# A change to a kernel

A Trainium2 kernel in raw Bass. Each change is traced through the code before it is run; then its result is given, and at the end why.

## The inputs

From the reference program:

~~~python
kernel_name = 'mk_adaln_ffn_d2_seqx_r8_0a114b'
~~~

The reference program's inputs, by name, type and shape:

~~~text
x: float32 [32, 32, 256]
cond_2048: float32 [32, 256]
L0_cond_b: float32 [256]
L0_ffn_attn_norm_w: float32 [256]
L0_ffn_q_w: float32 [2048, 256]
L0_ffn_k_w: float32 [512, 256]
L0_ffn_v_w: float32 [512, 256]
L0_ffn_o_w: float32 [256, 2048]
L0_ffn_q_norm_w: float32 [128]
L0_ffn_k_norm_w: float32 [128]
L0_ffn_ffn_norm_w: float32 [256]
L0_ffn_gate_w: float32 [8, 256]
L0_ffn_wg: float32 [8, 176, 256]
L0_ffn_wu: float32 [8, 176, 256]
L0_ffn_wd: float32 [8, 256, 176]
L1_cond_ada_w: float32 [256, 1536]
L1_cond_ada_b: float32 [1536]
L1_cond_qkv_w: float32 [256, 6144]
L1_cond_qkv_b: float32 [6144]
L1_cond_out_w: float32 [2048, 256]
L1_cond_out_b: float32 [256]
L1_cond_ffn_w1: float32 [256, 1024]
L1_cond_ffn_b1: float32 [1024]
L1_cond_ffn_w2: float32 [1024, 256]
L1_cond_ffn_b2: float32 [256]
L1_ffn_A: float32 [8, 64, 256]
L1_ffn_B: float32 [8, 256, 64]
L1_ffn_Wr: float32 [8, 256]
L1_ffn_br: float32 [8]
~~~

## The kernel

This version passes the check below. Parts that the changes do not touch are left out, as marked.

~~~python
from contextlib import ExitStack
import numpy as np
import concourse.bass as bass
from concourse import mybir
ALU = mybir.AluOpType
ACT = mybir.ActivationFunctionType
F32 = mybir.dt.float32
U32 = mybir.dt.uint32
F32R = mybir.dt.float32r
AX_X = mybir.AxisListType.X
P = 128
D = 256
DH = 128
DK = D // P
BATCH, SEQ = 32, 32
TOK = BATCH * SEQ
TILES = TOK // P
BT = P // SEQ
HQ, HKV = 16, 4
REP = HQ // HKV
BANK = 512
CHUNKS = TOK // BANK
CB = BANK // SEQ
CT = BANK // P
QKV0 = 2 * HKV * DH + HQ * DH
NPROJ = QKV0 // BANK
NE, INTER = 8, 176
EI = NE * INTER
MI = EI // P
GROUPS = HQ // 4
MLP = 4 * D
MM = MLP // P
RANK = 64
ER = NE * RANK
MR = ER // P
NADA = 6 * DK
# ... lines 37 to 41 left out
SS = 3
# ... lines 43 to 55 left out
def build_program(nc, x_tok, x_T, cond_T, cols, consts, rope_w, w_qkv0, w_o0, w_gate0, w_moe, w_ada,
                  w_attn1, w_ffn1, w_lora, w_r, out):
    with ExitStack() as ctx:
        def sb(name, shape, dt=F32):
            return ctx.enter_context(nc.sbuf_tensor(name, shape, dt))
        def sem(name):
            return ctx.enter_context(nc.semaphore(name))
# ... lines 63 to 68 left out
        ada = sb("ada", [P, NADA, BATCH])
        xT = sb("xT", [P, DK, TOK])
        yT = sb("yT", [P, DK, TOK])
        act_hi = sb("act_hi", [P, DK, TOK], F32R)
        act_lo = sb("act_lo", [P, DK, TOK], F32R)
        hid = sb("hid", [P, TILES, D])
        xres = sb("xres", [P, TILES, D])
# ... lines 76 to 82 left out
        bd = sb("bd", [P, 2, 16, BT, SEQ])
# ... lines 84 to 88 left out
        stat = sb("stat", [P, 48])
        half = sb("half", [P, HQ])
        ssq = sb("ssq", [P, 2, HKV + HQ])
# ... lines 92 to 96 left out
        bst = sb("bst", [P, TILES, 8])
        ps = ctx.enter_context(nc.psum_tensor("ps", [P, 8, BANK], F32))
        comb_dram = nc.dram_tensor("comb_dram", [2, NE, TOK], F32, kind="Internal").ap()
        def c_(name, k=0, n=1):
            return col[:, COLS[name][0] + k:COLS[name][0] + k + n]
# ... lines 102 to 117 left out
        NQK = QKV0 - BANK
        NR = 5
        diag = work[:, 0:SEQ * P].rearrange("p (k n) -> p k n", k=SEQ)
        raw_, qr, kn, r2, qkT, v0_ = carve([NR * BANK, NQK, BANK, BANK, NQK, 2 * BANK])
# ... lines 122 to 134 left out
        mt = zx[:, 2 * D:4 * D].rearrange("p (r n) -> p r n", r=2)
        x2s = qT1.rearrange("p (t n) -> p t n", t=TILES)
        z2 = kT1.rearrange("p (t n) -> p t n", t=TILES)
        g32 = v1_[:, 0:2 * BANK].rearrange("p (r n) -> p r n", r=2)
# ... lines 139 to 141 left out
        w_hi2 = w_hi[:].rearrange("p s k n -> p (s k) n")
        w_lo2 = w_lo[:].rearrange("p s k n -> p (s k) n")
        def flat(ap):
            return ap.rearrange("p a b -> p (a b)")
        def f32(ap):
            return ap.bitcast(F32)
        def batches(ap, n):
            return ap.rearrange("p (b l) -> p b l", b=n)
        def over(ap, n):
            return ap.unsqueeze(len(ap.shape)).broadcast_to([*ap.shape, n])
        def rep(ap, n):
            return ap.unsqueeze(1).broadcast_to([ap.shape[0], n, ap.shape[1]])
        ld_x = sem("ld_x")
        ld_cols = sem("ld_cols")
# ... lines 156 to 166 left out
        s_out1 = sem("out1")
# ... lines 168 to 172 left out
        s_hm_used = sem("hm_used")
        s_slice_lo = sem("slice_lo")
# ... lines 175 to 180 left out
        s_squares = sem("squares")
# ... lines 182 to 185 left out
        s_ada_mm = sem("ada_mm")
        s_bd_zero = sem("bd_zero")
        s_frstd = sem("frstd")
        s_lnst = sem("lnst")
        s_lrstd = sem("lrstd")
        s_ln2st = sem("ln2st")
        s_l2rstd = sem("l2rstd")
        s_diag = sem("diag")
# ... lines 194 to 197 left out
        s_v0_ready = sem("v0_ready")
        s_raw_ready = sem("raw_ready")
        s_s0 = sem("s0")
        s_qkT_in_psum = sem("qkT_in_psum")
        s_qkT_copied = sem("qkT_copied")
        s_pv0_copied = sem("pv0_copied")
        s_y1 = sem("y1")
# ... lines 205 to 218 left out
        s_pv1 = sem("pv1")
        s_pv1_hi = sem("pv1_hi")
        s_s1_shifted = sem("s1_shifted")
        s_e1 = sem("e1")
        s_x2T = sem("x2T")
        s_x2s_copied = sem("x2s_copied")
        s_ffn_up = sem("ffn_up")
        s_glo = sem("glo")
        s_gelu = sem("gelu")
        s_ffn_down = sem("ffn_down")
# ... lines 229 to 232 left out
        s_dve_chain = sem("dve_chain")
# ... lines 234 to 239 stand in the diff
        s_hnT = sem("hnT")
# ... lines 241 to 245 left out
        s_x1_ready = sem("x1_ready")
        s_z_ready = sem("z_ready")
        s_xn1_ready = sem("xn1_ready")
# ... lines 249 to 253 left out
        s_xn3_ready = sem("xn3_ready")
        s_bd1 = sem("bd1")
        s_ghi = sem("ghi")
# ... lines 257 to 259 left out
        s_wsel = sem("wsel")
# ... lines 261 to 273 stand in the diff
            return (s_out1, 4 * (u + 1)) if s == 3 else (s_proj1, 12 * u + 4 * (s + 1))
# ... lines 275 to 351 left out
        def _(pool):
            G = nc.gpsimd
            done = [0]
            def link(ins):
                done[0] += 1
                ins.then_inc(s_pool_chain, 1)
                pool.wait_ge(s_pool_chain, done[0])
            def inv_root(dst, src, n, scale, eps, done_sem):
                link(G.tensor_scalar(dst, src, scale, eps, ALU.mult, ALU.add))
                G.tensor_tensor(dst, dst, half[:, 0:n], ALU.pow).then_inc(done_sem, 1)
# ... lines 362 to 365 left out
            def slice_lo(n, f, parts):
                pool.wait_ge(s_slice_hi, n + 1)
# ... lines 368 to 373 stand in the diff
                pool.wait_ge(s_squares, (4 * QK + 1) * t + 1)
# ... lines 375 to 382 stand in the diff
                    dst = nrt[:, t % 2, a:a + n]
                    link(G.tensor_scalar(dst, ssq[:, t % 2, a:a + n], r, r, ALU.mult, ALU.mult))
                    link(G.tensor_scalar(dst, dst, 1.0 / DH, 1e-6, ALU.mult, ALU.add))
# ... lines 386 to 395 stand in the diff
            for f in range(MI):
# ... lines 397 to 411 stand in the diff
        def _(act):
            A = nc.scalar.activation
            squares = [0]
            def square(src, n, total):
                if squares[0] >= 3:
                    act.wait_ge(s_squares, squares[0] - 2)
                A(junk[:, squares[0] % 3, 0:n], src, ACT.Square, accum_out=total).then_inc(s_squares, 1)
                squares[0] += 1
# ... lines 420 to 423 left out
            def slice_hi(n, f, parts):
                uses = f // SS + 1 if n < MI else (MI - 1 - f % SS) // SS + 1 + f // SS + 1
                act.wait_ge(ld_slice[f % SS], 16 * uses)
                A(flat(strm_hi[:, f % SS, 0:parts, :]), raw_t[:, f % SS, 0:parts * P], ACT.Copy).then_inc(s_slice_hi, 1)
            act.wait_ge(ld_cols, 16)
# ... lines 429 to 435 stand in the diff
                act.wait_ge(s_ytok_T, t + 1)
                A(hid[:, t, :], ps[:, 7, 0:D], ACT.Copy).then_inc(s_ytok_copied, 1)
                square(ps[:, 7, 0:D], D, stat[:, t:t + 1])
# ... lines 439 to 445 stand in the diff
                        act.wait_ge(s_pv0, 4 * (t - 1))
                    A(v0[:, t % 2, :], src, ACT.Copy, scale=stat[:, 8 + t:9 + t]).then_inc(s_v0_ready, 1)
# ... lines 448 to 450 left out
                m = QK * t + k
# ... lines 452 to 466 stand in the diff
                for j in range(4):
# ... lines 468 to 509 left out
            def take_x1(t):
# ... lines 511 to 519 stand in the diff
                    if k < 8:
                        if k == 0 and u >= 1:
                            act.wait_ge(s_s1, u)
                        dst, b = (qT1, "bq") if k < 4 else (kT1, "bk")
                        h = k % 4
                        A(dst[:, h * BANK:(h + 1) * BANK], src, ACT.Identity,
                          bias=c_(b, 4 * j + h)).then_inc(s_q1_copied, 1)
                    else:
# ... lines 528 to 535 stand in the diff
                        act.wait_ge(s_out1, n - SS + 1)
                    A(flat(strm_hi[:, n % SS]), ps[:, 4 + n % 2, :], ACT.Identity,
# ... lines 538 to 554 stand in the diff
                        if WSLOTS <= i < NP1:
# ... lines 556 to 573 stand in the diff
                A(g32[:, n % 2, :], ps[:, 4 + n % 4, :], ACT.Gelu, bias=c_("b1", m)).then_inc(s_gelu, 1)
                if n >= 4 and n % 2 == 0 and SS + (n - 4) // 2 < MM:
                    f = SS + (n - 4) // 2
                    act.wait_ge(s_ffn_down, CHUNKS * (f - SS + 1) if f > SS + 1 else (3 if f == SS else 4))
                    slice_hi(MI + f, f, 4)
# ... lines 579 to 589 left out
        def _(dve):
            done = [0]
            V = nc.vector
            def link(ins):
                done[0] += 1
                ins.then_inc(s_dve_chain, 1)
# ... lines 596 to 626 stand in the diff
                V.tensor_tensor(tables[:, i, :], k_("cos" if i % 2 == 0 else "sin"), ropew[:, i, :],
                                ALU.mult).then_inc(s_tables_ready, 1)
            dve.wait_ge(s_ada_mm, 1)
            V.tensor_tensor(ada[:], ps[:, 4, 0:NADA * BATCH].rearrange("p (n b) -> p n b", n=NADA),
                            over(c_("adab", 0, NADA), BATCH), ALU.add).then_inc(s_ada_ready, 1)
# ... lines 632 to 639 stand in the diff
                    m = QK * t + k
# ... lines 641 to 654 stand in the diff
                    V.tensor_tensor(q4, s4, rep(tables[:, i, :], 4), ALU.mult)
# ... lines 656 to 669 left out
            def softmax0_head(t):
                dve.wait_ge(s_nrm_ready, 2 * t + 2)
                dve.wait_ge(s_s0, t + 1)
                V.tensor_tensor(sm_s[:], ps[:, 4, :].rearrange("p (h k) -> p h k", h=HQ),
                                over(nrm[:, t % 2, HKV:HKV + HQ], SEQ), ALU.mult).then_inc(s_s0_taken, 1)
                dve.wait_ge(s_s0_taken, t + 1)
# ... lines 676 to 682 stand in the diff
                        dve.wait_ge(s_bd_zero, 1)
                    softmax0_head(s - 1)
                    softmax_tail(s_e0, s, (s - 1) % 2, s_bd0, s_pv0, 4 * (s - 2) if s >= 3 else 0)
# ... lines 686 to 694 stand in the diff
                    dve.wait_ge(s_squares, (4 * QK + 1) * (s - 1) + 1)
                    V.tensor_tensor(hid[:, s - 1, :], ps[:, 7, 0:D], hid[:, s - 1, :], ALU.add).then_inc(s_hid_attn, 1)
# ... lines 697 to 744 left out
# ... lines 745 to 752 stand in the diff
                    dve.wait_ge(s_hm_ready, n)
                V.tensor_tensor(hu_, sg[:, n % 2, :], ps[:, 5 + 2 * (n % 2), :], ALU.mult).then_inc(s_hu_ready, 1)
                dve.wait_ge(s_hu_ready, n + 1)
                dve.wait_ge(ld_cb[m % SS], 32 * (m // SS + 1))
                if n >= 3:
                    dve.wait_ge(s_hm_used, n - 2)
# ... lines 759 to 787 stand in the diff
                    if t < a + CT:
                        dve.wait_ge(s_x1_ready, t // 2 + 1)
                        ln_stats(xres[:, t, :], t, s_lnst)
                    if a + 1 <= t <= a + CT:
# ... lines 792 to 794 left out
# ... lines 795 to 810 stand in the diff
                                           flat(f32(strm_hi[:, n % SS])), ALU.add, ALU.subtract).then_inc(s_pv1_lo, 1)
# ... lines 812 to 821 left out
            def gated(acc, gate, bias, c, m):
                s = slice(c * BANK, (c + 1) * BANK)
# ... lines 824 to 833 stand in the diff
                    if t < (c + 1) * CT:
                        dve.wait_ge(s_x2s_copied, t + 1)
                        ln_stats(x2s[:, t, :], t, s_ln2st)
                    if t > c * CT:
                        dve.wait_ge(s_l2rstd, t)
                        ln_apply(z2[:, t - 1, :], x2s[:, t - 1, :], t - 1, 40, s_z2_ready)
# ... lines 840 to 860 stand in the diff
                dve.wait_ge(s_gelu, n + 1)
                if n >= 4:
                    dve.wait_ge(s_ffn_down, n - 3)
                V.tensor_copy(w_hi2[:, n % 4, :], g32[:, n % 2, :]).then_inc(s_ghi, 1)
                dve.wait_ge(s_ghi, n + 1)
                V.tensor_tensor(w_lo2[:, n % 4, :], g32[:, n % 2, :], f32(w_hi2[:, n % 4, :]),
                                ALU.subtract).then_inc(s_glo, 1)
            dve.wait_ge(s_x2_ready, DK * CHUNKS)
            for c in range(CHUNKS):
                s = slice(c * BANK, (c + 1) * BANK)
                dve.wait_ge(s_ffn_down, NF - CHUNKS + 1 + c)
# ... lines 872 to 897 left out
        def _(pe):
# ... lines 899 to 901 left out
            def split_mm(dst, terms, start=True, stop=True):
                for i, (ah, al, bh, bl) in enumerate(terms):
                    mm(dst, ah, bh, start=start and i == 0, stop=False)
                    mm(dst, ah, bl, start=False, stop=False)
# ... lines 906 to 912 stand in the diff
                          stop=(delay == SEQ - 1))
# ... lines 914 to 920 left out
            def turn_y(t):
# ... lines 922 to 924 left out
                for m in range(DK):
                    last = nc.tensor.transpose(ps[:, 7, m * P:(m + 1) * P], yT[:, m, tokens(t)], ident)
# ... lines 927 to 952 stand in the diff
                pe.wait_ge(s_qkT_copied, QK * (t + 1))
                if t == 0:
                    pe.wait_ge(s_ada_ready, 1)
                if t >= 1:
# ... lines 957 to 964 stand in the diff
# ... lines 965 to 985 left out
            for s in range(TILES + 1):
# ... lines 987 to 989 left out
                if s >= 1:
                    if s == 1:
                        pe.wait_ge(ld_o0, 16)
# ... lines 993 to 1000 stand in the diff
            pe.wait_ge(s_qkT_copied, QK * TILES)
# ... lines 1002 to 1020 left out
            def halves(f, part, s):
# ... lines 1022 to 1028 stand in the diff
                if n < CHUNKS:
# ... lines 1030 to 1033 left out
                if n >= 2:
# ... lines 1035 to 1041 stand in the diff
                              raw_t[:, m % SS, 2 * D:3 * D], start=(m == 0 and t % 2 == 0), stop=(m == MI - 1),
# ... lines 1043 to 1056 left out
            def turn_z(t):
                pe.wait_ge(s_z_ready, t + 1)
                if t >= 2:
                    pe.wait_ge(s_xn1_ready, t - 1)
                    pe.wait_ge(s_xT1_copied, t - 1)
                for m in range(DK):
                    nc.tensor.transpose(ps[:, 4 + t % 2, m * P:(m + 1) * P], z[:, t % 2, m * P:(m + 1) * P], ident)
                for m in range(DK):
                    last = nc.tensor.transpose(ps[:, 6 + t % 2, m * P:(m + 1) * P], xres[:, t, m * P:(m + 1) * P], ident)
                last.then_inc(s_zT, 1)
            def proj1(u):
                j, c = divmod(u, CHUNKS)
# ... lines 1069 to 1074 stand in the diff
                    if k % 4 == 0:
# ... lines 1076 to 1085 left out
            def scores1(u):
                pe.wait_ge(s_q1_copied, 12 * u + 8)
                if u >= 1:
                    pe.wait_ge(s_s1_shifted, u)
                for h in range(4):
                    for t in range(CT):
                        for b in range(BT):
                            q = h * BANK + t * P + b * SEQ
                            k = 4 * h + t
                            last = mm(ps[b * SEQ:(b + 1) * SEQ, 2, k * SEQ:(k + 1) * SEQ], qT1[:, q:q + SEQ],
                                      kT1[:, q:q + SEQ], start=True, stop=True)
                last.then_inc(s_s1, 1)
            def pv1(u, h):
                n = 4 * u + h
                if h == 0:
                    pe.wait_ge(s_q1_copied, 12 * (u + 1))
                    pe.wait_ge(s_bd1, BT * (u + 1))
                if n >= 2:
                    pe.wait_ge(s_pv1_lo, n - 1)
                for t in range(CT):
                    last = mm(ps[:, 4 + n % 2, t * P:(t + 1) * P], v1[:, u % 2, t, h * DH:(h + 1) * DH],
                              bd[:, u % 2, 4 * h + t].rearrange("p b q -> p (b q)"), start=True, stop=True)
                last.then_inc(s_pv1, 1)
            def out1(u, h):
                n = 4 * u + h
                i = 4 * (u // CHUNKS) + 3
                w = i % WSLOTS
                pe.wait_ge(s_pv1_lo, n + 1)
                if h == 0:
                    pe.wait_ge(s_piece_lo, NPROJ + i + 1)
                    if u >= 1:
                        pe.wait_ge(s_acc1, DK * u)
                for m in range(DK):
                    at = (h % 2) * D + m * P
                    last = split_mm(ps[:, 6 + m, :], [(w_hi[:, w, h // 2, at:at + P], w_lo[:, w, h // 2, at:at + P],
# ... lines 1121 to 1135 stand in the diff
                    if t >= 2:
                        pe.wait_ge(s_x2s_copied, t - 1)
                    for m in range(DK):
                        last = nc.tensor.transpose(ps[:, 2 + t % 2, m * P:(m + 1) * P], xT[:, m, tokens(t)], ident)
                    last.then_inc(s_x2T, 1)
            def turn_z2(c):
                for t in range(c * CT, (c + 1) * CT):
# ... lines 1143 to 1145 left out
                    for m in range(DK):
                        last = nc.tensor.transpose(ps[:, t % 2, m * P:(m + 1) * P], z2[:, t, m * P:(m + 1) * P], ident)
                    last.then_inc(s_z2T, 1)
# ... lines 1149 to 1172 stand in the diff
                if c == 0:
# ... lines 1174 to 1187 left out
            for n in range(NF + 2):
# ... lines 1189 to 1196 stand in the diff
            def lora_up(n):
# ... lines 1198 to 1243 left out
        np.tile(causal, (BT, 1)), np.tile(np.arange(NE), (P, 1))], axis=1).astype(np.float32)
def kernel(**inputs):
# ... lines 1246 to 1253 left out
    cols = np.concatenate([
        _by_row(a["cond_2048"].T, DK).reshape(P, -1), _columns(a["L0_cond_b"]), _columns(a["L0_ffn_attn_norm_w"]),
# ... lines 1256 to 1262 stand in the diff
        return w.reshape(DK, P, n, P).transpose(2, 1, 0, 3).reshape(n, P, D)
# ... lines 1264 to 1292 left out
~~~

## The check

Each version is built for the chip and then run in the instruction-level simulator with its race detector on. The run must end, and the outputs must be finite and agree with the reference within bounds. A version can fail by a data race, a semaphore race, a deadlock, NaN or inf, wrong values, a read of memory that it has not written, or a refusal by the build. The simulator fills memory that was never written with NaN and refuses most reads of bytes that still belong to an earlier tile.

## Change 1, to the kernel above

~~~diff
--- before.py
+++ after.py
@@ -234,6 +234,9 @@
         s_yw_ready = sem("yw_ready")
         s_conv_step = sem("conv_step")
         s_conv_mm = sem("conv_mm")
+        s_tap11 = sem("tap11")
+        s_mod = sem("mod")
+        s_mod_hi = sem("mod_hi")
         s_tables_ready = sem("tables_ready")
         s_ada_ready = sem("ada_ready")
         s_bd0 = sem("bd0")
@@ -261,13 +264,26 @@
         s_hmk_ready = sem("hmk_ready")
         block = ctx.enter_context(nc.Block())
         QK = NPROJ - 1
+        QK_BANK = (2, 3, 0, 1, 2)
+        TAPS0 = SEQ // 2
         U = GROUPS * CHUNKS
         NP1 = 4 * GROUPS
         NM = CHUNKS * MI
         NF = CHUNKS * MM
         NL = CHUNKS * MR
         HD = DH // 2
+        MOE = [(m, c) for m in range(MI - 2) for c in range(CHUNKS)] + [
+            (MI - 2, 0), (MI - 1, 0), (MI - 2, 1), (MI - 1, 1)]
+        Z_BEHIND = (4, 6, 8, 10)
         FFN = [(0, 0), (1, 0), (0, 1), (1, 1)] + [(m, c) for m in range(2, MM) for c in range(CHUNKS)]
+        def tap(engine, c, m, delay):
+            src = batches(xT[:, m, c * BANK:(c + 1) * BANK], CB)
+            dst = batches(yT[:, m, c * BANK:(c + 1) * BANK], CB)
+            weight = c_("convw", m * SEQ + SEQ - 1 - delay)
+            if delay == 0:
+                return engine.tensor_scalar(dst, src, weight, c_("convb", m), ALU.mult, ALU.add)
+            return engine.scalar_tensor_tensor(dst[:, :, delay:SEQ], src[:, :, 0:SEQ - delay], weight,
+                                               dst[:, :, delay:SEQ], ALU.mult, ALU.add)
         def piece_free(i):
             j, s = divmod(i - WSLOTS, 4)
             u = CHUNKS * j + CHUNKS - 1
@@ -368,6 +384,8 @@
                 G.tensor_tensor(flat(strm_lo[:, f % SS, 0:parts, :]), raw_t[:, f % SS, 0:parts * P],
                                 flat(f32(strm_hi[:, f % SS, 0:parts, :])), ALU.subtract).then_inc(s_slice_lo, 1)
             link(G.memset(half[:], -0.5))
+            pool.wait_ge(ld_x, 16)
+            pool.wait_ge(ld_cols, 16)
             for i in range(NPROJ):
                 piece_lo(i, i % RAWS, i)
             def stats0(t):
@@ -375,8 +393,8 @@
                 inv_root(stat[:, 8 + t:9 + t], stat[:, t:t + 1], 1, 1.0 / D, 1e-6, s_yrstd)
                 r = stat[:, 8 + t:9 + t]
                 pool.wait_ge(s_yrstd, t + 1)
-                for a, n, k in ((0, HKV, 1), (HKV, HQ, QK)):
-                    pool.wait_ge(s_squares, (4 * QK + 1) * t + 1 + 4 * k)
+                pool.wait_ge(s_squares, (4 * QK + 1) * (t + 1))
+                for a, n in ((0, HKV), (HKV, HQ)):
                     if t >= 2:
                         pool.wait_ge(s_s0_taken, t - 1)
                         pool.wait_ge(s_roped, QK * (t - 1))
@@ -386,10 +404,15 @@
                     link(G.tensor_tensor(dst, dst, half[:, 0:n], ALU.pow))
                     G.tensor_scalar(nrm[:, t % 2, a:a + n], dst, r, 1.0 if a == 0 else DH ** -0.5,
                                     ALU.mult, ALU.mult).then_inc(s_nrm_ready, 1)
-            pool.wait_ge(s_ada_mm, 1)
-            G.memset(bd[:], 0.0).then_inc(s_bd_zero, 1)
             for t in range(TILES):
+                if t < 4:
+                    for delay in range(t * SEQ // 4, (t + 1) * SEQ // 4):
+                        tap(G, 1, 1, delay).then_inc(s_tap11, 1)
+                        pool.wait_ge(s_tap11, delay + 1)
                 stats0(t)
+                if t == 0:
+                    pool.wait_ge(s_ada_mm, 1)
+                    G.memset(bd[:], 0.0).then_inc(s_bd_zero, 1)
             for t in range(TILES):
                 pool.wait_ge(s_squares, (4 * QK + 1) * TILES + t + 1)
                 inv_root(stat[:, 24 + t:25 + t], stat[:, 16 + t:17 + t], 1, 1.0 / D, 1e-6, s_frstd)
@@ -397,15 +420,25 @@
                 slice_lo(f, f, 4)
                 if f >= 2 and f - 2 < 6:
                     piece_lo(NPROJ + f - 2, (f - 2) % RAWS, f - 2)
-            for t in range(TILES):
-                pool.wait_ge(s_lnst, t + 1)
-                inv_root(stat[:, 32 + t:33 + t], bst[:, t, 7:8], 1, 1.0, 1e-6, s_lrstd)
+            def mod_lo(n, t, done_sem):
+                pool.wait_ge(s_mod_hi, n + 1)
+                G.tensor_tensor(act_lo[:, :, t * P:(t + 1) * P], mt[:, t % 2, :].rearrange("p (m n) -> p m n", m=DK),
+                                f32(act_hi[:, :, t * P:(t + 1) * P]), ALU.subtract).then_inc(done_sem, 1)
+            for c in range(CHUNKS):
+                for t in range(c * CT, (c + 1) * CT + 2):
+                    if t < (c + 1) * CT:
+                        pool.wait_ge(s_lnst, t + 1)
+                        inv_root(stat[:, 32 + t:33 + t], bst[:, t, 7:8], 1, 1.0, 1e-6, s_lrstd)
+                    if t >= c * CT + 2:
+                        mod_lo(t - 2, t - 2, s_xn1_ready)
             for i in range(6, NP1):
                 piece_lo(NPROJ + i, i % RAWS, i % WSLOTS)
             for c in range(CHUNKS):
                 for t in range(c * CT, (c + 1) * CT):
                     pool.wait_ge(s_ln2st, t + 1)
                     inv_root(stat[:, 40 + t:41 + t], bst[:, t, 7:8], 1, 1.0, 1e-6, s_l2rstd)
+                for t in range(c * CT, (c + 1) * CT):
+                    mod_lo(TILES + t, t, s_xn3_ready)
             for f in range(MM + MR):
                 slice_lo(MI + f, f, 4 if f < MM else 2)
         @block.scalar
@@ -429,7 +462,7 @@
             act.wait_ge(ld_consts, 16)
             for delay in range(SEQ):
                 A(diag[:, delay, :], ident, ACT.Copy,
-                  scale=c_("convw", SEQ - 1 - delay)).then_inc(s_diag, 1)
+                  scale=c_("convw", 2 * SEQ - 1 - delay)).then_inc(s_diag, 1)
             for i in range(NPROJ):
                 piece_hi(i, i % RAWS, i)
             def take_y(t):
@@ -439,7 +472,7 @@
             def take_proj(t, k):
                 n = NPROJ * t + k
                 act.wait_ge(s_proj0, n + 1)
-                src = ps[:, n % 2, :]
+                src = ps[:, k % 4, :]
                 if k == NPROJ - 1:
                     act.wait_ge(s_yrstd, t + 1)
                     if t >= 2:
@@ -452,15 +485,16 @@
                 if m >= NR:
                     act.wait_ge(s_roped, m - NR + 1)
                 A(raw[:, m % NR, :], src, ACT.Copy).then_inc(s_raw_ready, 1)
+                at = HKV + 4 * k if k < QK - 1 else 0
                 for h in range(4):
-                    square(src[:, h * DH:(h + 1) * DH], DH, ssq[:, t % 2, 4 * k + h:4 * k + h + 1])
+                    square(src[:, h * DH:(h + 1) * DH], DH, ssq[:, t % 2, at + h:at + h + 1])
             def take_qkT(t):
                 if t >= 1:
                     act.wait_ge(s_s0, t)
                 for k in range(QK):
                     f = QK * t + k
                     act.wait_ge(s_qkT_in_psum, f + 1)
-                    A(qkT[:, k * BANK:(k + 1) * BANK], ps[:, 2 + f % 2, :], ACT.Copy).then_inc(s_qkT_copied, 1)
+                    A(qkT[:, k * BANK:(k + 1) * BANK], ps[:, QK_BANK[k], :], ACT.Copy).then_inc(s_qkT_copied, 1)
             def take_pv0(t):
                 if t >= 1:
                     act.wait_ge(s_o0, t)
@@ -511,9 +545,16 @@
                 act.wait_ge(s_zT, t + 1)
                 src = ps[:, 6 + t % 2, 0:D].rearrange("p (m n) -> p m n", m=DK)
                 A(xT[:, :, t * P:(t + 1) * P], src, ACT.Copy).then_inc(s_xT1_copied, 1)
+            def mod_hi(n, t):
+                act.wait_ge(s_mod, n + 1)
+                A(act_hi[:, :, t * P:(t + 1) * P], mt[:, t % 2, :].rearrange("p (m n) -> p m n", m=DK),
+                  ACT.Copy).then_inc(s_mod_hi, 1)
             def take_proj1(u):
                 j = u // CHUNKS
                 for k in range(12):
+                    if u == 0 and k in Z_BEHIND:
+                        take_x1(CT + Z_BEHIND.index(k))
+                        mod_hi(CT + Z_BEHIND.index(k), CT + Z_BEHIND.index(k))
                     n = 12 * u + k
                     act.wait_ge(s_proj1, n + 1)
                     src = ps[:, n % 2, :]
@@ -528,8 +569,8 @@
                         if k == 8 and u >= 2:
                             act.wait_ge(s_pv1, 4 * (u - 1))
                         A(v1[:, u % 2, k - 8, :], src, ACT.Copy).then_inc(s_q1_copied, 1)
-            def take_pv1(u):
-                for h in range(4):
+            def take_pv1(u, heads):
+                for h in heads:
                     n = 4 * u + h
                     act.wait_ge(s_pv1, n + 1)
                     if n >= SS:
@@ -538,17 +579,17 @@
                       bias=c_("bv", 4 * (u // CHUNKS) + h)).then_inc(s_pv1_hi, 1)
             for t in range(CT):
                 take_x1(t)
+                mod_hi(t, t)
             for u in range(U + 1):
                 if u < U:
                     take_proj1(u)
-                if u == 0:
-                    for t in range(CT, TILES):
-                        take_x1(t)
                 if u >= 1:
-                    take_pv1(u - 1)
+                    take_pv1(u - 1, (0, 1))
                 if u < U:
                     act.wait_ge(s_s1_shifted, u + 1)
                     A(sm_e[:], sm_s[:], ACT.Exp, scale=DH ** -0.5).then_inc(s_e1, 1)
+                if u >= 1:
+                    take_pv1(u - 1, (2, 3))
                 j = u // CHUNKS
                 if u < U:
                     for i in ((4 * j + 6, 4 * j + 7, 4 * j + 8) if u % CHUNKS == CHUNKS - 1 else (4 * j + 5,)):
@@ -556,18 +597,22 @@
                             used_sem, count = piece_free(i)
                             act.wait_ge(used_sem, count)
                             piece_hi(NPROJ + i, i % RAWS, i % WSLOTS)
-                if u == U - 1:
-                    for t in range(CT):
-                        act.wait_ge(s_x2T, t + 1)
-                        A(x2s[:, t, :], ps[:, 2 + t % 2, 0:D], ACT.Copy).then_inc(s_x2s_copied, 1)
+            for t in range(CT):
+                act.wait_ge(s_x2T, t + 1)
+                A(x2s[:, t, :], ps[:, 2 + t % 2, 0:D], ACT.Copy).then_inc(s_x2s_copied, 1)
             act.wait_ge(s_out1, 4 * U)
             slice_hi(MI, 0, 4)
+            for t in range(CT):
+                mod_hi(TILES + t, t)
             slice_hi(MI + 1, 1, 4)
             for t in range(CT, TILES):
                 act.wait_ge(s_x2T, t + 1)
                 A(x2s[:, t, :], ps[:, 2 + t % 2, 0:D], ACT.Copy).then_inc(s_x2s_copied, 1)
             slice_hi(MI + 2, 2, 4)
             for n, (m, c) in enumerate(FFN):
+                if n == 2:
+                    for t in range(CT, TILES):
+                        mod_hi(TILES + t, t)
                 act.wait_ge(s_ffn_up, n + 1)
                 if n >= 2:
                     act.wait_ge(s_glo, n - 1)
@@ -596,31 +641,25 @@
                 dve.wait_ge(s_dve_chain, done[0])
             dve.wait_ge(ld_x, 16)
             dve.wait_ge(ld_cols, 16)
-            def tap(c, m, delay):
-                src = batches(xT[:, m, c * BANK:(c + 1) * BANK], CB)
-                dst = batches(yT[:, m, c * BANK:(c + 1) * BANK], CB)
-                weight = c_("convw", m * SEQ + SEQ - 1 - delay)
-                if delay == 0:
-                    return V.tensor_scalar(dst, src, weight, c_("convb", m), ALU.mult, ALU.add)
-                return V.scalar_tensor_tensor(dst[:, :, delay:SEQ], src[:, :, 0:SEQ - delay], weight,
-                                              dst[:, :, delay:SEQ], ALU.mult, ALU.add)
             def split_y(c, m):
                 s = slice(c * BANK, (c + 1) * BANK)
                 link(V.tensor_scalar(act_hi[:, m, s], yT[:, m, s], c_("anw", m), None, ALU.mult))
                 V.scalar_tensor_tensor(act_lo[:, m, s], yT[:, m, s], c_("anw", m), f32(act_hi[:, m, s]),
                                        ALU.mult, ALU.subtract).then_inc(s_yw_ready, 1)
-            n = 0
             for delay in range(SEQ):
-                for m in range(DK):
+                if delay:
+                    dve.wait_ge(s_conv_step, min(2 * delay - 1, TAPS0 + delay))
+                tap(V, 0, 0, delay).then_inc(s_conv_step, 1)
+                if delay < TAPS0:
                     if delay:
-                        dve.wait_ge(s_conv_step, n - 1)
-                    tap(0, m, delay).then_inc(s_conv_step, 1)
-                    n += 1
-            dve.wait_ge(s_conv_step, n)
-            for m in range(DK):
-                split_y(0, m)
+                        dve.wait_ge(s_conv_step, 2 * delay)
+                    tap(V, 1, 0, delay).then_inc(s_conv_step, 1)
+            dve.wait_ge(s_conv_step, SEQ + TAPS0)
+            split_y(0, 0)
             dve.wait_ge(s_conv_mm, 1)
-            V.tensor_scalar(yT[:, 0, BANK:2 * BANK], ps[:, 2, :], c_("convb", 0), None, ALU.add).then_inc(s_y1, 1)
+            V.tensor_scalar(yT[:, 1, 0:BANK], ps[:, 2, :], c_("convb", 1), None, ALU.add).then_inc(s_y1, 1)
+            dve.wait_ge(s_y1, 1)
+            split_y(0, 1)
             dve.wait_ge(ld_consts, 16)
             dve.wait_ge(ld_small, 48)
             for i in range(4):
@@ -632,8 +671,6 @@
             dve.wait_ge(s_ada_ready, 1)
             for i in (DK, 4 * DK):
                 link(V.tensor_scalar(ada[:, i:i + DK, :], ada[:, i:i + DK, :], 1.0, None, ALU.add))
-            dve.wait_ge(s_y1, 1)
-            split_y(1, 0)
             dve.wait_ge(s_tables_ready, 4)
             def rope(t):
                 for k in range(QK):
@@ -641,14 +678,14 @@
                     dve.wait_ge(s_raw_ready, m + 1)
                     src = raw[:, m % NR, :]
                     i = 0
-                    if k == 0:
+                    if k == 0 and t >= 1:
+                        dve.wait_ge(s_qkT_in_psum, QK * t)
+                    if k == QK - 1:
                         dve.wait_ge(s_nrm_ready, 2 * t + 1)
                         link(V.tensor_tensor(kn.rearrange("p (h d) -> p h d", h=4), src.rearrange("p (h d) -> p h d", h=4),
                                              over(nrm[:, t % 2, 0:HKV], DH), ALU.mult))
                         src = kn
                         i = 2
-                        if t >= 1:
-                            dve.wait_ge(s_qkT_in_psum, QK * t)
                     s4 = src.rearrange("p (h d) -> p h d", h=4)
                     q4 = qr[:, k * BANK:(k + 1) * BANK].rearrange("p (h d) -> p h d", h=4)
                     r4 = r2.rearrange("p (h d) -> p h d", h=4)
@@ -676,7 +713,6 @@
                 link(V.tensor_tensor(sm_s[:], sm_s[:], rep(k_("causal"), HQ), ALU.add))
                 link(V.tensor_reduce(sm_m[:], sm_s[:], AX_X, ALU.max))
                 V.tensor_tensor(sm_s[:], sm_s[:], over(sm_m[:], SEQ), ALU.subtract).then_inc(s_s0_shifted, 1)
-            QUARTER = SEQ // 4
             for s in range(TILES + 1):
                 if s >= 1:
                     if s == 1:
@@ -686,9 +722,12 @@
                 if s < TILES:
                     rope(s)
                 if s < 4:
-                    for delay in range(s * QUARTER, (s + 1) * QUARTER):
-                        link(tap(1, 1, delay))
+                    step = (SEQ - TAPS0) // 4
+                    for delay in range(TAPS0 + s * step, TAPS0 + (s + 1) * step):
+                        link(tap(V, 1, 0, delay))
                     if s == 3:
+                        split_y(1, 0)
+                        dve.wait_ge(s_tap11, SEQ)
                         split_y(1, 1)
                 if s >= 1:
                     dve.wait_ge(s_o0, s)
@@ -745,8 +784,7 @@
             link(V.tensor_tensor(rt[:, 7], rt[:, 7], over(rt[:, 6, :, 0], NE), ALU.mult))
             link(V.tensor_tensor(rt[:, 8], rt[:, 8], over(rt[:, 6, :, 1], NE), ALU.mult))
             V.tensor_tensor(rt[:, 9], rt[:, 7], rt[:, 8], ALU.add).then_inc(s_comb, 1)
-            for n in range(NM):
-                m, c = divmod(n, CHUNKS)
+            for n, (m, c) in enumerate(MOE):
                 dve.wait_ge(s_sg_ready, n + 1)
                 dve.wait_ge(s_moe_u, n + 1)
                 if n >= 1:
@@ -759,29 +797,28 @@
                 V.tensor_tensor(hm[:, n % 3, :], hu_, cb[:, m % SS, c * BANK:(c + 1) * BANK],
                                 ALU.mult).then_inc(s_hm_ready, 1)
             dve.wait_ge(ld_xtok, 16)
-            for a in range(4):
-                t2 = slice(2 * a, 2 * a + 2)
-                if a == 0:
-                    dve.wait_ge(s_hm_used, NM)
-                link(V.tensor_tensor(hid[:, t2, :], ps[:, a, :].rearrange("p (b n) -> p b n", b=2), hid[:, t2, :], ALU.add))
-                V.tensor_tensor(xres[:, t2, :], xres[:, t2, :], hid[:, t2, :], ALU.add).then_inc(s_x1_ready, 1)
+            def residual1(c):
+                dve.wait_ge(s_hm_used, NM - CHUNKS * (CHUNKS - 1 - c))
+                for a in range(c * CT // 2, (c + 1) * CT // 2):
+                    t2 = slice(2 * a, 2 * a + 2)
+                    link(V.tensor_tensor(hid[:, t2, :], ps[:, a, :].rearrange("p (b n) -> p b n", b=2), hid[:, t2, :],
+                                         ALU.add))
+                    V.tensor_tensor(xres[:, t2, :], xres[:, t2, :], hid[:, t2, :], ALU.add).then_inc(s_x1_ready, 1)
             def ln_stats(src, t, done_sem):
                 link(V.bn_stats(bst[:, t, 0:6], src))
                 V.bn_aggr(bst[:, t, 6:8], bst[:, t, 0:6]).then_inc(done_sem, 1)
             def ln_apply(dst, src, t, r, done_sem):
                 V.tensor_scalar(dst, src, bst[:, t, 6:7], stat[:, r + t:r + t + 1], ALU.subtract,
                                 ALU.mult).then_inc(done_sem, 1)
-            def modulate(src, t, scale, shift, done_sem):
+            def modulate(src, n, t, scale, shift, done_sem):
                 four = "p (m b l) -> p m b l"
-                s = slice(t * P, (t + 1) * P)
                 b4 = slice(BT * t, BT * (t + 1))
                 m4 = mt[:, t % 2, :].rearrange(four, m=DK, b=BT)
-                m3 = mt[:, t % 2, :].rearrange("p (m n) -> p m n", m=DK)
+                if t >= 2:
+                    dve.wait_ge(done_sem, t - 1)
                 link(V.tensor_tensor(m4, src.rearrange(four, m=DK, b=BT),
                                      over(ada[:, scale * DK:(scale + 1) * DK, b4], SEQ), ALU.mult))
-                link(V.tensor_tensor(m4, m4, over(ada[:, shift * DK:(shift + 1) * DK, b4], SEQ), ALU.add))
-                link(V.tensor_copy(act_hi[:, :, s], m3))
-                V.tensor_tensor(act_lo[:, :, s], m3, f32(act_hi[:, :, s]), ALU.subtract).then_inc(done_sem, 1)
+                V.tensor_tensor(m4, m4, over(ada[:, shift * DK:(shift + 1) * DK, b4], SEQ), ALU.add).then_inc(s_mod, 1)
             def ln1(tiles):
                 a = tiles[0]
                 for t in range(a, a + CT + 2):
@@ -795,16 +832,18 @@
                         ln_apply(z[:, (t - 1) % 2, :], xres[:, t - 1, :], t - 1, 32, s_z_ready)
                     if t >= a + 2:
                         dve.wait_ge(s_zT, t - 1)
-                        modulate(ps[:, 4 + t % 2, 0:D], t - 2, 1, 0, s_xn1_ready)
+                        modulate(ps[:, 4 + t % 2, 0:D], t - 2, t - 2, 1, 0, s_xn1_ready)
+            residual1(0)
             ln1(range(0, CT))
+            residual1(1)
             ln1(range(CT, TILES))
             def softmax1_head(u):
                 dve.wait_ge(s_s1, u + 1)
                 s4 = ps[:, 2, :].rearrange("p (h k) -> p h k", h=16)
                 link(V.tensor_reduce(sm_m[:], s4, AX_X, ALU.max))
                 V.tensor_tensor(sm_s[:], s4, over(sm_m[:], SEQ), ALU.subtract).then_inc(s_s1_shifted, 1)
-            def low_heads(u):
-                for h in range(4):
+            def low_heads(u, heads):
+                for h in heads:
                     n = 4 * u + h
                     dve.wait_ge(s_pv1_hi, n + 1)
                     V.scalar_tensor_tensor(flat(strm_lo[:, n % SS]), ps[:, 4 + n % 2, :], c_("bv", 4 * (u // CHUNKS) + h),
@@ -824,10 +863,10 @@
                 link(V.scalar_tensor_tensor(batches(yT[:, m, s], CB), batches(acc, CB), c_(bias, m),
                                             over(ada[:, gate * DK + m, CB * c:CB * (c + 1)], SEQ), ALU.add, ALU.mult))
                 return V.tensor_tensor(xT[:, m, s], xT[:, m, s], yT[:, m, s], ALU.add)
-            def residual2(c):
+            def residual2(c, ms):
                 dve.wait_ge(s_acc1, DK * (U - CHUNKS + c + 1))
                 dve.wait_ge(s_xT1_copied, TILES)
-                for m in range(DK):
+                for m in ms:
                     gated(yT[:, m, c * BANK:(c + 1) * BANK], 2, "outb", c, m).then_inc(s_x2_ready, 1)
             def norm2(c):
                 for t in range(c * CT, (c + 1) * CT + 1):
@@ -840,21 +879,28 @@
             def modulate2(c):
                 for t in range(c * CT, (c + 1) * CT):
                     dve.wait_ge(s_z2T, t + 1)
-                    modulate(ps[:, t % 2, 0:D], t, 4, 3, s_xn3_ready)
+                    modulate(ps[:, t % 2, 0:D], TILES + t, t, 4, 3, s_xn3_ready)
             for u in range(U + 1):
+                if u >= 1:
+                    low_heads(u - 1, (0, 1))
+                if u == U:
+                    residual2(0, (0,))
                 if u < U:
                     softmax1_head(u)
                 if u >= 1:
-                    if u == U:
-                        residual2(0)
-                        norm2(0)
-                    low_heads(u - 1)
+                    low_heads(u - 1, (2,))
+                if u == U:
+                    residual2(0, (1,))
+                if u >= 1:
+                    low_heads(u - 1, (3,))
                 if u < U:
                     softmax_tail(s_e1, u + 1, u % 2, s_bd1, s_pv1, 4 * (u - 1) if u >= 2 else 0)
+                if u == U:
+                    norm2(0)
                 if u >= 1:
                     add_out(u - 1)
-            residual2(1)
             modulate2(0)
+            residual2(1, range(DK))
             norm2(1)
             modulate2(1)
             for n in range(NF):
@@ -906,7 +952,7 @@
                     last = mm(dst, al, bh, start=False, stop=stop and i == len(terms) - 1)
                 return last
             pe.wait_ge(ld_x, 16)
-            src, dst = batches(xT[:, 0, BANK:2 * BANK], CB), batches(ps[:, 2, :], CB)
+            src, dst = batches(xT[:, 1, 0:BANK], CB), batches(ps[:, 2, :], CB)
             for delay in range(SEQ):
                 pe.wait_ge(s_diag, delay + 1)
                 last = mm(dst[:, :, delay:SEQ], diag[:, delay, :], src[:, :, 0:SEQ - delay], start=(delay == 0),
@@ -927,26 +973,27 @@
                 last.then_inc(s_ytok_T, 1)
             def proj(t):
                 for k in range(NPROJ):
-                    n = NPROJ * t + k
                     if t == 0:
                         pe.wait_ge(s_piece_lo, k + 1)
-                    if n >= 2:
-                        a, b = divmod(n - 2, NPROJ)
-                        if b == NPROJ - 1:
-                            pe.wait_ge(s_v0_ready, a + 1)
-                        else:
-                            pe.wait_ge(s_squares, (4 * QK + 1) * a + 1 + 4 * (b + 1))
-                    split_mm(ps[:, n % 2, :],
+                        if k == 2:
+                            pe.wait_ge(s_y1, 1)
+                    if k >= 4:
+                        pe.wait_ge(s_squares, (4 * QK + 1) * t + 1 + 4 * (k - 3))
+                    split_mm(ps[:, k % 4, :],
                              [(act_hi[:, m, tokens(t)], act_lo[:, m, tokens(t)], w_hi[:, k, m, :], w_lo[:, k, m, :])
                               for m in range(DK)]).then_inc(s_proj0, 1)
             def turn_qk(t):
                 for k in range(QK):
                     f = QK * t + k
                     pe.wait_ge(s_roped, f + 1)
-                    if f >= 2:
-                        pe.wait_ge(s_qkT_copied, f - 1)
+                    if k < 3:
+                        pe.wait_ge(s_squares, (4 * QK + 1) * t + 1 + 4 * (k + 3))
+                    elif k == 3:
+                        pe.wait_ge(s_v0_ready, t + 1)
+                    else:
+                        pe.wait_ge(s_qkT_copied, QK * t + 1)
                     for h in range(4):
-                        last = nc.tensor.transpose(ps[:, 2 + f % 2, h * DH:(h + 1) * DH],
+                        last = nc.tensor.transpose(ps[:, QK_BANK[k], h * DH:(h + 1) * DH],
                                                    qr[:, k * BANK + h * DH:k * BANK + (h + 1) * DH], ident)
                     last.then_inc(s_qkT_in_psum, 1)
             def scores0(t):
@@ -957,8 +1004,8 @@
                     pe.wait_ge(s_s0_taken, t)
                 for h in range(HQ):
                     for b in range(BT):
-                        q = BANK + h * P + b * SEQ
-                        k = (h // REP) * P + b * SEQ
+                        q = h * P + b * SEQ
+                        k = HQ * P + (h // REP) * P + b * SEQ
                         last = mm(ps[b * SEQ:(b + 1) * SEQ, 4, h * SEQ:(h + 1) * SEQ], qkT[:, q:q + SEQ],
                                   qkT[:, k:k + SEQ], start=True, stop=True)
                 last.then_inc(s_s0, 1)
@@ -993,8 +1040,6 @@
                     pv0(s - 1)
                     oproj(s - 1)
                 if s < TILES:
-                    if s == 0:
-                        pe.wait_ge(s_y1, 1)
                     turn_qk(s)
                     scores0(s)
             pe.wait_ge(ld_small, 48)
@@ -1022,7 +1067,7 @@
                 return [(strm_hi[:, f % SS, part + k, :], strm_lo[:, f % SS, part + k, :], act_hi[:, k, s], act_lo[:, k, s])
                         for k in range(DK)]
             def moe_up(n):
-                m, c = divmod(n, CHUNKS)
+                m, c = MOE[n]
                 s = slice(c * BANK, (c + 1) * BANK)
                 if c == 0:
                     pe.wait_ge(s_slice_lo, m + 1)
@@ -1035,7 +1080,7 @@
                     pe.wait_ge(s_hu_ready, n - 1)
                 split_mm(ps[:, 5 + 2 * (n % 2), :], halves(m, DK, s)).then_inc(s_moe_u, 1)
             def moe_down(n):
-                m, c = divmod(n, CHUNKS)
+                m, c = MOE[n]
                 pe.wait_ge(s_hm_ready, n + 1)
                 for t in range(CT):
                     last = mm(ps[:, 2 * c + t // 2, (t % 2) * D:(t % 2 + 1) * D], hm[:, n % 3, t * P:(t + 1) * P],
@@ -1069,6 +1114,8 @@
                 s = slice(c * BANK, (c + 1) * BANK)
                 pe.wait_ge(s_xn1_ready, CT * (c + 1))
                 for k in range(12):
+                    if u == 0 and k in Z_BEHIND:
+                        turn_z(CT + Z_BEHIND.index(k))
                     n = 12 * u + k
                     i = 4 * j + k // 4
                     w = i % WSLOTS
@@ -1121,15 +1168,6 @@
                                                        flat(strm_hi[:, n % SS]), flat(strm_lo[:, n % SS]))],
                                     start=(h == 0), stop=(h == 3))
                 last.then_inc(s_out1, 1)
-            def heads1(u):
-                pv1(u, 0)
-                pv1(u, 1)
-                out1(u, 0)
-                pv1(u, 2)
-                out1(u, 1)
-                pv1(u, 3)
-                out1(u, 2)
-                out1(u, 3)
             def turn_x2(c):
                 pe.wait_ge(s_x2_ready, DK * (c + 1))
                 for t in range(c * CT, (c + 1) * CT):
@@ -1149,24 +1187,32 @@
             pe.wait_ge(s_x1_ready, 1)
             for t in range(CT):
                 turn_z(t)
-            pe.wait_ge(s_x1_ready, 4)
+            pe.wait_ge(s_x1_ready, 2)
             for u in range(U + 1):
                 if u < U:
                     proj1(u)
-                    scores1(u)
-                if u == 0:
-                    for t in range(CT, TILES):
-                        turn_z(t)
+                if u == 1:
                     pe.wait_ge(s_xn1_ready, TILES)
                     pe.wait_ge(s_xT1_copied, TILES)
-                if u == U:
-                    pe.wait_ge(s_s1_shifted, U)
-                    turn_x2(0)
                 if u >= 1:
-                    heads1(u - 1)
+                    pv1(u - 1, 0)
+                    pv1(u - 1, 1)
+                if u < U:
+                    if u == 0:
+                        pe.wait_ge(s_x1_ready, 4)
+                    scores1(u)
+                if u >= 1:
+                    out1(u - 1, 0)
+                    pv1(u - 1, 2)
+                    out1(u - 1, 1)
+                    pv1(u - 1, 3)
+                    out1(u - 1, 2)
+                    if u == U:
+                        pe.wait_ge(s_s1_shifted, U)
+                        turn_x2(0)
+                    out1(u - 1, 3)
             pe.wait_ge(s_q1_copied, 12 * U)
             turn_z2(0)
-            turn_x2(1)
             def ffn_up(n):
                 m, c = FFN[n]
                 s = slice(c * BANK, (c + 1) * BANK)
@@ -1189,8 +1235,8 @@
                 if n < NF:
                     ffn_up(n)
                 if n == 1:
+                    turn_x2(1)
                     turn_z2(1)
-                    pe.wait_ge(s_xn3_ready, TILES)
                 if n >= 2:
                     ffn_down(n - 2)
             pe.wait_ge(s_x4_ready, DK)
@@ -1256,7 +1302,7 @@
         _columns(a["L0_ffn_ffn_norm_w"]), _columns(a["L1_cond_ada_b"]), _columns(qkv_b[0]), _columns(qkv_b[1]),
         _columns(qkv_b[2]), _columns(a["L1_cond_out_b"]), _columns(a["L1_cond_ffn_b1"]), _columns(a["L1_cond_ffn_b2"]),
         np.broadcast_to(a["L1_ffn_br"], (P, NE))], axis=1)
-    wqkv0 = np.concatenate([a["L0_ffn_k_w"], a["L0_ffn_q_w"], a["L0_ffn_v_w"]]).T
+    wqkv0 = np.concatenate([a["L0_ffn_q_w"], a["L0_ffn_k_w"], a["L0_ffn_v_w"]]).T
     wqkv1 = a["L1_cond_qkv_w"].reshape(DK, P, 3, GROUPS, BANK).transpose(3, 2, 1, 0, 4).reshape(GROUPS, 3, P, PIECE)
     wo1 = a["L1_cond_out_w"].reshape(GROUPS, 1, 4, P, D).transpose(0, 1, 3, 2, 4).reshape(GROUPS, 1, P, PIECE)
     def up_slices(w, n):
~~~

### Trace

1. Inventory, in diff order.
   - Semaphores `s_tap11`, `s_mod`, `s_mod_hi`; `QK_BANK`, `TAPS0`=16, `MOE`, `Z_BEHIND`, shared `tap`.
   - GpSimd: x/cols waits, taps of yT (c=1, m=1), one squares wait in `stats0`, bd memset moved, `mod_lo` writing act_lo.
   - ScalarE: diag weights for m=1, `k % 4` banks, ssq offsets, `mod_hi` writing act_hi, `take_pv1` split, x2s copies moved.
   - VectorE: fewer taps, y1 now yT[:,1,0:512], K piece last in rope, MOE order, `residual1(c)`, shorter `modulate`, split `residual2`/`low_heads`, `norm2` moved.
   - TensorE: conv for m=1, proj banks 0..3, `turn_qk` banks, scores offsets, MOE order, `turn_z` inside `proj1(0)`, heads interleaved, `turn_x2(1)` moved to n==1, an xn3 wait removed.
   - Host: q, k, v order.

2. Constants: QKV0 = 1024+2048 = 3072, so NPROJ=6, QK=5; TILES=8, CT=4, MI=11, U=8, MM=8, SS=3.

3. Conv chain on VectorE. Up to delay 15 there are two taps per delay. Delay 1 waits min(1,17)=1 and then 2. Delay 16 waits min(31,32)=31, which is tap (0,0,15). Delay 17 waits 33 = 32+1. The last wait is 48 = `SEQ + TAPS0`. Each wait covers the previous write of the same yT block.

4. GpSimd taps: each increments `s_tap11` and waits `delay + 1`, and VectorE waits `s_tap11, SEQ` before `split_y(1, 1)`. At t=3 the last eight taps precede `stats0(3)`, which VectorE needed in rope(3) already, so no cycle arises. The operands are all SBUF, so the rule against GpSimd in PSUM is kept.

5. Does the conv result in bank 2 survive projection? Piece k=2 of tile 0 is the first to write bank 2, and `if k == 2: pe.wait_ge(s_y1, 1)` holds it until VectorE has read the bank. The diagonal weight `2 * SEQ - 1 - delay` matches m=1.

6. Projection banks are 0,1,2,3,0,1. k=4 waits squares 21t+5 (k=0 read), k=5 waits 21t+9 (k=1 read). `turn_qk` uses 2,3,0,1,2: k=0 waits 21t+13 (piece 2), k=1 21t+17 (piece 3), k=2 21t+21 (piece 4), k=3 `s_v0_ready` (piece 5 in bank 1), k=4 the first qkT copy. proj(t+1) comes after `scores0(t)`, which waits all copies. Banks are ordered.

7. Layout after the q,k,v swap: q heads sit at `h * P` in qkT, K at 16*128 = 2048 = piece 4. ssq puts K at 0 and q at 4+4k, matching nrm's `0:HKV` and the rest. Values agree.

8. MOE order ends (9,0),(10,0),(9,1),(10,1), n=18..21. `residual1(0)` waits hm_used 20, when n=19 has finished every c=0 sum. It reads banks 0 and 1 while n=20,21 write banks 2 and 3. Slot 0 of raw_t is now released at n=20 rather than n=19; the load waits for the later slices are left out, so this cannot be decided. Whether zx shares bytes with a live MoE buffer is likewise left out.

9. First layer norm, c=0. VectorE modulate(2) waits xn1_ready 1; GpSimd at t=2 computes lrstd(2) first, then `mod_lo(0)` needs mod_hi 1, and ScalarE needs s_mod 1 from modulate(0). All can run. c=1: `turn_z(4)` comes before piece k=4 of `proj1(0)`; ScalarE takes x1(4) and mod_hi(4) before copying k=4; the projections up to k=5 need only copies to k=3. turn_z(6) at k=8 needs xn1_ready 5, supplied by GpSimd at t=6. This runs through.

10. `proj1(0)` writes banks 0 and 1 after x1_ready 2, and `scores1(0)` writes bank 2 after x1_ready 4, both after the residual reads.

11. Heads at u=1: pv1(0,0), pv1(0,1), scores1(1), out1(0,0), and so on. ScalarE takes heads 0,1, then Exp after s1_shifted 2, then heads 2,3; VectorE does heads 0,1, softmax head, head 2, head 3. out1(0,2) needs pv1_lo 3, which depends on scores1(1), issued earlier. At u=8 `turn_x2(0)` needs x2_ready 2, given after low_heads(7,(2,)), and ScalarE reaches its x2s copies after pv1_hi 32, which needs pv1 32 and out1 29. No cycle here.

12. FFN entry, by engine. TensorE: `turn_z2(0)`, then the loop: n=0 does `ffn_up(0)`, n=1 does `ffn_up(1)` and only then `turn_x2(1)`, `turn_z2(1)`. FFN begins (0,0),(1,0), so these two need weight slices MI+0 and MI+1.

13. Who supplies strm_lo for those slices? Only GpSimd, in `for f in range(MM + MR): slice_lo(MI + f, ...)`. This loop stands after the whole `for c in range(CHUNKS)` loop. In c=1 GpSimd waits `s_ln2st, t + 1` with t=4, that is 5, and later mod_hi 13..16.

14. Who raises s_ln2st to 5? VectorE in `norm2(1)`, at `dve.wait_ge(s_x2s_copied, t + 1)` with t=4, value 5. The fifth copy is ScalarE's, after `act.wait_ge(s_x2T, 5)`. x2T 5 comes from `turn_x2(1)`, which now stands behind ffn_up(0) and ffn_up(1) on TensorE.

15. Does `ffn_up(0)` hold for the low slice? The line after its `if c == 0:` is left out; `moe_up` has `pe.wait_ge(s_slice_lo, m + 1)` under the same test. Matmuls of split weights read strm_lo, which VectorE last filled with attention heads, so a wait for s_slice_lo 12 has to stand there. With it the ring is closed: ffn_up(0) → slice_lo(MI) → GpSimd c=1 ln2st 5 → norm2(1) → x2s copy 5 → x2T 5 → turn_x2(1) → ffn_up(0).

16. Could the ring be opened elsewhere? Before the change `turn_x2(1)` stood directly after `turn_z2(0)`, before the FFN loop, so ln2st 5..8 could be reached first and GpSimd needed nothing more from c=1. A second ring exists too: mod_hi for c=1 is issued by ScalarE at `if n == 2`, after it has waited ffn_up 1 and 2, while GpSimd's `mod_lo` for c=1 precedes slice_lo. Neither can be opened by timing.

17. Weighing: the early phases close on their printed waits. The unseen raw_t load waits and zx aliasing are possible races only. The FFN ring is met on every schedule; the one inference is the slice wait in `ffn_up`, without which the weights would be read unordered. The forecast is a hang at the start of layer 1's FFN, with TensorE held at ffn_up(0).

Verdict before the run: it deadlocks (chance of passing: 4 in 100).

### Result

The version was refused by the build.

~~~text
ValueError: I-222: Engine Pool is invalid for TensorScalarPtr instruction. Must be DVE. A scalar_tensor_tensor runs only on the Vector engine (DVE), and the compiler refuses the program. Use nc.vector.scalar_tensor_tensor
  line 1335, in kernel: build_program(nc, out=out, **aps)
  line 367, in build_program: @block.gpsimd
  line 410, in _: tap(G, 1, 1, delay).then_inc(s_tap11, 1)
  line 285, in tap: return engine.scalar_tensor_tensor(dst[:, :, delay:SEQ], src[:, :, 0:SEQ - delay], weight,
~~~

## Trying a fix

The build refuses Pool as the engine of a `scalar_tensor_tensor`, which runs only on VectorE. `tap(G, 1, 1, delay)`, new in the change, takes the `tensor_scalar` branch at delay 0 and that form at delays 1 to 31. No other printed GpSimd call uses it. A repair can keep the taps on GpSimd as a linked multiply and an add, with 512 floats of scratch. `hid[:, 6:8, :]` has them: its printed writer is `take_y`, which for tiles 6 and 7 follows the finished yT and so `s_tap11` 32. A left-out view of `hid` is unlikely but possible. The ring of steps 12 to 15 would show next. GpSimd must supply slices MI and MI+1 before its c=1 waits, where ScalarE has already issued both high parts.

~~~diff
--- before.py
+++ after.py
@@ -408,5 +408,13 @@
                 if t < 4:
                     for delay in range(t * SEQ // 4, (t + 1) * SEQ // 4):
-                        tap(G, 1, 1, delay).then_inc(s_tap11, 1)
+                        if delay == 0:
+                            last = tap(G, 1, 1, 0)
+                        else:
+                            src = batches(xT[:, 1, BANK:2 * BANK], CB)[:, :, 0:SEQ - delay]
+                            dst = batches(yT[:, 1, BANK:2 * BANK], CB)[:, :, delay:SEQ]
+                            part = batches(flat(hid[:, 6:8, :]), CB)[:, :, delay:SEQ]
+                            link(G.tensor_scalar(part, src, c_("convw", 2 * SEQ - 1 - delay), 1.0, ALU.mult, ALU.mult))
+                            last = G.tensor_tensor(dst, dst, part, ALU.add)
+                        last.then_inc(s_tap11, 1)
                         pool.wait_ge(s_tap11, delay + 1)
                 stats0(t)
@@ -440,5 +448,8 @@
                 for t in range(c * CT, (c + 1) * CT):
                     mod_lo(TILES + t, t, s_xn3_ready)
-            for f in range(MM + MR):
+                if c == 0:
+                    slice_lo(MI, 0, 4)
+                    slice_lo(MI + 1, 1, 4)
+            for f in range(2, MM + MR):
                 slice_lo(MI + f, f, 4 if f < MM else 2)
         @block.scalar
~~~

Both GpSimd forms are already accepted in this kernel. The link orders product before sum, and the wait for `s_tap11` frees the scratch for the next delay; its count stays 32. The two early slices need only high parts issued before ScalarE waits for `s_x2T` 5, so ffn_up(0) and ffn_up(1) can run. Left are a hidden alias of `hid` and the left-out load waits, above all for slot 0 of `raw_t` in the new MoE order. Passing is somewhat likelier than not. Chance of passing: 66 in 100.

The patched version passed the check.

The run confirms that split taps on GpSimd build and agree; the patched version was not run on a chip. The patch cures the fault and keeps the change, and the run names no further place. The slice hunk was not tested alone, and its ring rests on a left-out wait in `ffn_up`. That `take_y` for tiles 6 and 7 follows `s_tap11` 32 rests on left-out lines. "its printed writer is `take_y`" is false: `hid[:, s - 1, :]` and `hid[:, t2, :]` are later written by VectorE.

## Why change 1 failed

The rule comes from the build's message: an operation has to exist on the engine that issues it, whatever memory its operands lie in. Before the change `tap` was defined inside the VectorE block and called only `V`, so the question could not arise. Pointer scalars on Pool are not the obstacle, since `stats0` gives the column `r` to `G.tensor_scalar` in the passing kernel too.

On a chip. The build refuses this version, so no program exists and nothing reaches a chip.

The trace in hindsight. Step 4 went wrong. It closed the Pool taps with "The operands are all SBUF, so the rule against GpSimd in PSUM is kept". That checks memory only and assumes that the engine has the instruction. The printed code gave the cue: `tap` used only `V` before the change, and the other printed `G` calls are `tensor_scalar`, `tensor_tensor` and `memset`.

Step 17's forecast of a hang was wrong for this version, since the build stops first. The ring of steps 12 to 16 was therefore never run. It rests on the `s_slice_lo` wait that step 15 infers in `ffn_up`, and no run had the taps mended and the ring left in place. The patched version does not have it: GpSimd makes the low parts for `ffn_up(0)` and `ffn_up(1)` before it waits for `s_ln2st` 5. The same order opens step 16's second ring, because those low parts no longer stand behind `mod_lo` for c=1.

To carry over. When a helper written for one engine is given an engine argument, check every instruction on every branch of it against what the build accepts on the new engine, before tracing waits. Operands in a legal memory do not show that the engine has the operation.
